# A change to a kernel

A Trainium2 kernel in raw Bass. Each change is traced through the code before it is run; then its result is given, and at the end why.

## The inputs

The reference program's inputs, by name, type and shape:

~~~text
L0_attn_x: float32 [4, 512, 256]
L0_attn_W_K: float32 [16, 128, 256]
L0_attn_W_Q: float32 [16, 128, 256]
L0_attn_W_V: float32 [16, 128, 256]
L0_attn_W_O: float32 [256, 2048]
L0_ffn_down_w: float32 [256, 128]
L0_ffn_down_b: float32 [128]
L0_ffn_up_w: float32 [128, 256]
L0_ffn_up_b: float32 [256]
L0_ffn_router_w: float32 [256, 8]
L0_ffn_router_b: float32 [8]
L0_ffn_shared_w1: float32 [128, 128]
L0_ffn_shared_b1: float32 [128]
L0_ffn_shared_w2: float32 [128, 128]
L0_ffn_shared_b2: float32 [128]
L0_ffn_core_w: float32 [256, 256]
L0_ffn_core_b: float32 [256]
L0_ffn_e0_w1: float32 [128, 128]
L0_ffn_e0_b1: float32 [128]
L0_ffn_e0_w2: float32 [128, 128]
L0_ffn_e0_b2: float32 [128]
L0_ffn_e1_w1: float32 [128, 256]
L0_ffn_e1_b1: float32 [256]
L0_ffn_e1_w2: float32 [256, 128]
L0_ffn_e1_b2: float32 [128]
L0_ffn_e2_w1: float32 [128, 384]
L0_ffn_e2_b1: float32 [384]
L0_ffn_e2_w2: float32 [384, 128]
L0_ffn_e2_b2: float32 [128]
L0_ffn_e3_w1: float32 [128, 512]
L0_ffn_e3_b1: float32 [512]
L0_ffn_e3_w2: float32 [512, 128]
L0_ffn_e3_b2: float32 [128]
L0_ffn_e4_w1: float32 [128, 128]
L0_ffn_e4_b1: float32 [128]
L0_ffn_e4_w2: float32 [128, 128]
L0_ffn_e4_b2: float32 [128]
L0_ffn_e5_w1: float32 [128, 256]
L0_ffn_e5_b1: float32 [256]
L0_ffn_e5_w2: float32 [256, 128]
L0_ffn_e5_b2: float32 [128]
L0_ffn_e6_w1: float32 [128, 384]
L0_ffn_e6_b1: float32 [384]
L0_ffn_e6_w2: float32 [384, 128]
L0_ffn_e6_b2: float32 [128]
L0_ffn_e7_w1: float32 [128, 512]
L0_ffn_e7_b1: float32 [512]
L0_ffn_e7_w2: float32 [512, 128]
L0_ffn_e7_b2: float32 [128]
L0_c: float32 [4, 256]
L0_wmod: float32 [256, 1536]
~~~

## The kernel

This version passes the check below. Parts that the changes do not touch are left out, as marked.

~~~python
from contextlib import ExitStack
import concourse.bass as bass
from concourse import mybir
F32 = mybir.dt.float32
F32R = mybir.dt.float32r
U32 = mybir.dt.uint32
ALU = mybir.AluOpType
ACT = mybir.ActivationFunctionType
AX = mybir.AxisListType
B, S, D, H, DH = 4, 512, 256, 16, 128
NU = B * H
NG = 4
HID = [128, 256, 384, 512, 128, 256, 384, 512]
NC = sum(HID) // 128
ORDER = [3, 2, 0, 1, 4, 5, 6, 7]
PLACE = [n for n, e in enumerate(ORDER) for _ in range(HID[e] // 128)]
LAG = 4
FIRST_ACC = 6
EULER = 2.718281828459045
WARM = 60, 16, 12
INV = 1.0 / float(DH) ** 0.5
BIG = 3.0e38
F_W1, F_DOWN, F_CORE, F_SH1, F_SH2, F_UP, F_RT = 0, 2560, 2816, 3328, 3456, 3584, 3840
F_END = 3856
W2_END = NC * 128
C_ID, C_MASK, C_EXM, C_IOTA, C_COST, C_RB, C_ONE, C_END = 0, 128, 640, 800, 808, 816, 824, 832
B_DOWN, B_SH1, B_B1, B_SH2, B_END = 0, 1, 2, 22, 23
P_OFF = [0, 128, 384, 768]
S_AT = [(1, 0), (2, 256), (1, 128), (0, 0)]
S_ORDER = [(1, [0, 2]), (0, [3]), (2, [1])]
T_BLK = [(0, 4), (4, 3), (8, 2), (7, 1)]
def unit(u):
    return u // 16, (u % 16) // 4, u % 4
def attention_plan():
    pre, post = {}, {}
    fill = {}
    def put(where, i, *events):
        where.setdefault(i, []).extend(events)
# ... lines 39 to 68 left out
        for ev in events:
            if ev[0] == "wh":
                loads.setdefault(i + 1, []).append(ev[1] + 2)
    for i in range(NU - 3):
        steps = list(fill.get(i, []))
        def add(*events):
            for ev in events:
                plan.append(ev)
                if steps and ev[0] in ("S", "q", "wo", "z", "v"):
                    plan.extend(steps.pop(0))
# ... lines 79 to 86 left out
        plan += post.get(i, [])
    u = NU - 1
    plan += [("S", u), ("wo", u // 2 - 2, 1), ("v", u // 2, 1), ("ex", u), ("ri", u), ("r", 0), ("rs", 0, 1),
             ("rs", 0, 2), ("pt", u - 1), ("ra",), ("wx", u // 2 - 2, 1), ("b1",), ("dn", 0), ("z", u - 2)]
    return plan + [("norm", u), ("ty", u), ("tr", u), ("z", u - 1), ("ld", 22)]
def ffn_plan():
    last = NU // 2 - 1
    at = {}
    def put(t, j, *events):
        at.setdefault((t, j), []).extend(events)
    put(0, 0, ("rs", 0, 3), ("rs", 0, 4), ("rs", 0, 5))
    put(0, 1, ("wo", last - 1, 0), ("rs", 0, 6), ("rs", 0, 7))
    put(0, 2, ("wo", last - 1, 1), ("rs", 0, 8), ("rs", 0, 9))
    put(0, 3, ("wh", 21))
    put(0, 4, ("rs", 0, 10), ("rs", 0, 11), ("rs", 0, 12))
    put(0, 5, ("rs", 0, 13), ("rs", 0, 14), ("pt", NU - 1))
    put(0, 6, ("wh", 22))
    put(0, 7, ("z", NU - 1))
    put(0, 8, ("wt", 0), ("wl", 0), ("wl", 1), ("wl", 2), ("st", 6, 0), ("st", 6, 1))
    put(0, 9, ("wo", last, 0), ("st", 6, 2), ("st", 6, 3))
    put(0, 10, ("wo", last, 1), ("wl", 3), ("nm", 6, 0))
    put(0, 11, ("nm", 6, 1), ("d0", 0))
    put(0, 12, ("d0", 1))
    put(0, 13, ("dn", 1), ("h2", 2, 0), ("d0", 2))
    put(0, 15, ("h2", 2, 1))
    for k, j in enumerate((14, 15, 15, 16)):
        put(0, j, ("st", 7, k))
    put(0, 17, ("nm", 7, 0), ("dta", 0))
    put(0, 18, ("nm", 7, 1), ("dta", 1))
    put(0, 19, ("dta", 2), ("xb", 0))
    put(0, 20, ("h2", 3, 0))
    put(1, 0, ("dt",))
    put(1, 4, ("h2", 3, 1))
    put(1, 5, ("D", 0))
    put(1, 6, ("hs", 0, 0))
    put(1, 8, ("gx", 0, 0), ("hs", 0, 1))
    put(1, 10, ("gx", 0, 1))
    for b, n in ((1, 5), (2, 23), (3, 44)):
        def at_(i, *events):
            put(*divmod(i, NC + 1), *events)
        at_(n, ("r", b))
        at_(n + 1, ("rs", b, 1), ("rs", b, 2))
        for c in range(4):
            at_(n + 2 + c, ("rp", b, c))
        late = (8, 8, 8, 9, 11, 11, 11, 14, 14, 14, 15, 15) if b == 1 else (8, 8, 8, 11, 14, 14, 14, 17, 17, 17, 18, 18)
        for k, m in enumerate(late, 3):
            at_(n + m, ("rs", b, k))
        at_(n + (21 if b > 1 else 17), ("wt", b))
    for t in range(1, B):
        late = 3 * (t == 1)
        put(t, 3, ("D", t))
        put(t, 6 + late // 3, ("o", t - 1))
        put(t, 8 + late, ("up", t - 1, 0))
        put(t, 9 + late, ("hs", t, 0))
        put(t, 10 + late, ("up", t - 1, 1))
        put(t, 11 + late, ("gx", t, 0), ("hs", t, 1))
        put(t, 13 + late, ("gx", t, 1))
        if t + 1 < B:
            put(t, 17, ("dn", t + 1))
            put(t, 19, ("xb", t))
    put(B - 1, 18, ("xb", B - 1))
    chunks = B * (NC + 1)
    plan, later = [], []
    for n in range(chunks + LAG + 1):
        m = n - LAG
        if 0 <= m < chunks and EXP_OF(m) != EXP_OF(m + 1) and EXP_OF(m) != (0, 1) or m == FIRST_ACC:
            t, e = EXP_OF(m) if m != FIRST_ACC else (0, 1)
            plan.append(("acc", t, e))
            if e and 8 * t + e + 3 < 8 * B:
                later.append(8 * t + e + 3)
        while later and ("wt", later[0] // 8) in plan and ("wl", 3) in plan:
            plan.append(("wl", later.pop(0)))
        if n < chunks:
            plan.append(("w1", n))
        if LAG <= n < chunks + LAG:
            plan.append(("w2", m))
        plan += at.get(divmod(n, NC + 1), [])
    plan += [("ug", B - 1, 0), ("ug", B - 1, 1), ("o", B - 1), ("up", B - 1, 0), ("up", B - 1, 1)]
    return plan
def EXP_OF(n):
    t, j = divmod(n, NC + 1)
    return t, (0 if j == 0 else 1 + PLACE[j - 1])
MISC = {"h": True, "q": True, "k": True, "v": True, "z": True, "wo": False, "h2": True, "r": False,
        "dn": True, "up": False, "wt": False, "D": False, "mg": False, "ms": False, "dt": False}
BY_V = (0, 1, 21, 22)
ACT_NM = ((0, 1), (1, 0), (1, 1))
OWN = [("acc", B - 1, 8)]
def build(nc, x, ct, wmod, wat, wfa, wfb, cst, bcol, b2, ub, cb, out, scr, scw):
    attention = attention_plan()
    plan = attention + ffn_plan()
    use, rd, last_of, bank_no, used_before = {}, {}, {}, {}, {}
    for n, ev in enumerate(plan):
        if ev[0] in MISC:
            use[ev] = len(use)
            free = range(5 if n < len(attention) else 2)
            bank_no[ev] = min(free, key=lambda k: use[last_of[k]] if k in last_of else -1)
            used_before[ev] = last_of.get(bank_no[ev])
            last_of[bank_no[ev]] = ev
            if MISC[ev[0]]:
                rd[ev] = len(rd)
    accs = [ev for ev in plan if ev[0] in ("acc",)]
    acc_no = {ev[1:]: n for n, ev in enumerate(accs)}
    last_chunk = {}
    first_chunk = {}
    for n in range(B * (NC + 1)):
        last_chunk[EXP_OF(n)] = n
        first_chunk.setdefault(EXP_OF(n), n)
    with ExitStack() as ctx:
        def sb(name, cols, dt=F32, parts=128):
            return ctx.enter_context(nc.sbuf_tensor(name, [parts, cols], dt))
        def sem(name):
            return ctx.enter_context(nc.semaphore(name))
        hh, hl = sb("hh", 4096, F32R), sb("hl", 4096, F32R)
        W = [sb("W0", 8192, F32R), sb("W1", 8192, F32R)]
        X = sb("X", 4096)
        tmp = sb("tmp", 1024)
        fb = sb("fb", 1024)
# ... lines 204 to 212 left out
        rs = sb("rs", 16)
# ... lines 214 to 225 left out
        with ExitStack() as att:
            def sa(name, cols, dt=F32):
                return att.enter_context(nc.sbuf_tensor(name, [128, cols], dt))
            qk = sa("qk", 2048, F32R)
            PB = sa("PB", 1280)
            pt0 = sa("pth0", 1280, F32R), sa("ptl0", 1280, F32R)
            vh, vl = sa("vh", 2048, F32R), sa("vl", 2048, F32R)
            pt1 = sa("pth1", 1280, F32R), sa("ptl1", 1280, F32R)
            pth, ptl = [pt0[0], pt1[0]], [pt0[1], pt1[1]]
            zt = sa("zt", 2048, F32R)
        ur = sb("ur", 2048, F32R)
        Gr = sb("Gr", 4096, F32R)
        G4h = sb("G4h", 512, F32R)
        gob = sb("gob", 256)
        ol, oh = sb("ol", 512, F32R), sb("oh", 512, F32R)
        wgw, G4l = sb("wgw", 512, F32R), sb("G4l", 512, F32R)
        prod = sb("prod", 1024)
        gxh, gxl = sb("gxh", 2048, F32R), sb("gxl", 2048, F32R)
        PS = [ctx.enter_context(nc.psum_tensor(f"S{n}", [128, 512], F32)) for n in range(3)]
        PT = [ctx.enter_context(nc.psum_tensor(f"T{n}", [128, 512], F32)) for n in range(2)]
        M = [ctx.enter_context(nc.psum_tensor(f"M{n}", [128, 512], F32)) for n in range(3)]
        HID_AT = PS + M[2:]
        ident = cc[:, C_ID:C_ID + 128]
        Yt = gab[:, 1024:2304]
        mask = cc[:, C_MASK:C_MASK + 512]
        s_x = [sem(f"s_x{b}") for b in range(B)]
        s_xh, s_nb = sem("s_xh"), sem("s_nb")
        s_ct, s_wm, s_wm2, s_c, s_b, s_bc, s_g, s_gb = (sem(n) for n in ("s_ct", "s_wm", "s_wm2", "s_c", "s_b", "s_bc", "s_g", "s_gb"))
        s_st = [sem("s_st0"), sem("s_st1")]
        s_wh, s_wl, s_wd, s_w1 = sem("s_wh"), sem("s_wl"), sem("s_wd"), sem("s_w1")
        s_sil, s_mod, s_mc, s_gr, s_gd = (sem(n) for n in ("s_sil", "s_mod", "s_mc", "s_gr", "s_gd"))
        mf, mh, me = sem("mf"), sem("mh"), sem("me")
        s_S, s_M, s_E, s_ty = (sem(n) for n in ("s_S", "s_M", "s_E", "s_ty"))
        s_pt = [sem("s_pt0"), sem("s_pt1")]
        s_ph, s_pl, s_pv = sem("s_ph"), sem("s_pl"), sem("s_pv")
        s_v, s_a, s_mh = sem("s_v"), sem("s_a"), sem("s_mh")
        s_ve, s_r0, s_xn = sem("s_ve"), sem("s_r0"), sem("s_xn")
        s_le, s_ra = sem("s_le"), sem("s_ra")
        s_f1, s_gh, s_gl, s_o, s_ac = (sem(n) for n in ("s_f1", "s_gh", "s_gl", "s_o", "s_ac"))
        s_y, s_hs, s_xg, s_xl = (sem(n) for n in ("s_y", "s_hs", "s_xg", "s_xl"))
        s_g0, s_gz, s_dt, s_dc = (sem(n) for n in ("s_g0", "s_gz", "s_dt", "s_dc"))
# ... lines 267 to 272 left out
        s_ws = [sem(f"s_ws{t}") for t in range(B)]
        s_wb = [sem(f"s_wb{n}") for n in range(4)]
        s_fin, s_out = sem("s_fin"), sem("s_out")
        def bank(ev):
            return (M + PT)[bank_no[ev]]
        def hi_done(eng, n):
            eng.wait_ge(s_w1, 1) if n == 1 else eng.wait_ge(s_wh, n + (n == 0))
        def lo_done(eng, n):
            if n in BY_V:
                eng.wait_ge(s_wd, 1 + BY_V.index(n))
            else:
                eng.wait_ge(s_wl, n - 1)
        def hT(b, k):
            s = slice(b * 1024 + k * 512, b * 1024 + k * 512 + 512)
            return hh[:, s], hl[:, s]
        def hTc(b, k, c):
            s = slice(b * 1024 + k * 512 + c * 128, b * 1024 + k * 512 + c * 128 + 128)
            return hh[:, s], hl[:, s]
        def wt(slot, at, n):
            return W[slot][:, at:at + n], W[slot][:, 4096 + at:4096 + at + n]
        def z_half(u, c2):
            e = u % 2
            return 2 * e + c2 if u // 2 % 2 == 0 else e + 2 * c2
        def zs(u):
            if u == NU - 2:
                both = ur[:, 1024:2048].rearrange("p (s a n) -> p s a n", s=2, a=2)
                return both[:, :, 0], both[:, :, 1]
            n, m = z_half(u, 0), z_half(u, 1)
            both = zt[:].rearrange("p (s a n) -> p s a n", s=4, a=2)[:, n:m + 1:m - n]
            return both[:, :, 0], both[:, :, 1]
        def zc(u, c2, c):
            if u == NU - 2:
                o = 1024 + c2 * 512 + 128 * c
                return ur[:, o:o + 128], ur[:, o + 256:o + 384]
            o = z_half(u, c2) * 512 + 128 * c
            return zt[:, o:o + 128], zt[:, o + 256:o + 384]
        def P_blocks(i, j0, n):
            a = P_OFF[i] + 128 * j0
            return PB[:, a:a + 128 * n].rearrange("p (j s c) -> p j c s", s=32, c=4)
        def Y_blocks(k, n):
            return Yt.rearrange("p (c k r) -> p k c r", c=4, k=10)[:, k:k + 3 * n - 2:3]
        def pt_block(t, j):
            k, n = T_BLK[j]
            return t[:].rearrange("p (b k r) -> p k b r", b=4, k=10)[:, k:k + n]
        def u_at(t):
            o = (t % 2) * 1024
            return ur[:, o:o + 512], ur[:, o + 512:o + 1024]
        def gx_at(t, k):
            o = (t % 2) * 1024 + k * 512
            return gxh[:, o:o + 512], gxl[:, o:o + 512]
        def acc_at(t):
            return stage[:, 1024 + (t % 2) * 512:1536 + (t % 2) * 512]
        def Gs(n):
            k = (n + 2) % 5
            if k == 4:
                return G4h[:], G4l[:]
            return Gr[:, k * 1024:k * 1024 + 512], Gr[:, k * 1024 + 512:k * 1024 + 1024]
        def wb_at(i):
            o = (i % 4 > 1) * 512
            return (gab if i % 4 in (0, 3) else tmp)[:, o:o + 512]
        def wT(t):
            return rows_r[0:96, (t % 2) * 512:512 + (t % 2) * 512]
        def wF(t):
            return fb[0:8, 0:512]
        def xn_at(ev):
            return stage[:, 0:1024] if ev[:2] in (("h2", 2), ("h2", 3)) else tmp[:]
        def lane(pair, a, n):
            return pair[0][:, a:a + n], pair[1][:, a:a + n]
        def piece(n):
            if n < 16:
                return wat[n // 4][:, (n % 4) * 1024:(n % 4) * 1024 + 1024], (n // 4) % 2, (n % 4) * 1024, 1024
            if n < 20:
                a = (n - 16) * 1024
                w = min(1024, F_END - a)
                return wfa[:, a:a + w], 0, a, w
            a = (n - 20) * 1024
            w = min(1024, W2_END - a)
            return wfb[:, a:a + w], 1, a, w
        def piece_after(n):
            if n < 8:
                return None
            if n < 20:
                return ("wo", 8 * (n // 4) - 9, 1)
            return (("q", NU - 1), ("k", NU - 1), ("v", NU // 2 - 1, 1))[n - 20]
# ... lines 357 to 359 left out
        def _(sp):
            def load(n):
                src, _, _, w = piece(n)
                sp.dma_start(stage[:, (n % 2) * 1024:(n % 2) * 1024 + w], src).then_inc(s_st[n % 2], 16)
            def load_x(b):
                sp.dma_start(X[:, b * 1024:b * 1024 + 1024], x[:, b * 1024:b * 1024 + 1024]).then_inc(s_x[b], 16)
            for n, done in enumerate((s_x[0], s_xh)):
                sp.dma_start(X[:, 512 * n:512 * n + 512], x[:, 512 * n:512 * n + 512]).then_inc(done, 16)
            sp.dma_start(cc[:, 0:128], cst[:, 0:128]).then_inc(s_id, 16)
            sp.dma_start(PB[:, 0:1024], wmod[:, 0:1024]).then_inc(s_wm, 16)
            load(0)
            load(1)
            sp.dma_start(cc[:, 128:], cst[:, 128:]).then_inc(s_c, 16)
            load_x(1)
            sp.dma_start(X[:, 2048:4096], wmod[:, 1024:3072]).then_inc(s_wm2, 16)
            for ev in plan:
                if ev[0] == "ms":
                    sp.wait_ge(mf, use[ev] + 1)
                    load_x(2)
                    load_x(3)
                elif ev[0] == "ld":
                    n = ev[1]
                    lo_done(sp, n - 2)
                    load(n)
                elif ev[0] == "wt":
                    t = ev[1]
                    sp.wait_ge(me, use[ev] + 1)
                    sp.dma_start(scw[8 * t:8 * t + 8, :], wF(t)).then_inc(s_ws[t], 16)
                elif ev[0] == "wl":
                    i = ev[1]
                    sp.wait_ge(s_ws[i // 8], 16)
                    if i in (0, 3):
                        sp.wait_ge(me, use[("wo", NU // 2 - 5 + 4 * (i == 3), 1)] + 1)
                    elif i < 3:
                        sp.wait_ge(mf, use[("h2", 1, 1)] + 1)
                    else:
                        sp.wait_ge(s_ac, acc_no[divmod(i - 4, 8)[0], (i - 4) % 8 + 1] + 1)
                    row = i // 8 * 8 + ORDER[i % 8]
                    sp.dma_start(wb_at(i), scw[row:row + 1, :].broadcast_to([128, 512])).then_inc(s_wb[i % 4], 16)
                elif ev[0] == "tr":
                    u = ev[1]
                    sp.wait_ge(s_ty, u + 1)
                    if u >= 2:
                        sp.wait_ge(mf, use[("z", u - 2)] + 1)
                    for b in range(4):
                        src = Yt[32 * b:32 * b + 32, :].rearrange("p (c n) -> p c n", c=4)
                        sp.dma_start(ptl[u % 2][:, 320 * b:320 * b + 320].bitcast(F32), src).then_inc(s_pt[u % 2], 16)
                elif ev == ("z", NU - 1):
                    sp.wait_ge(s_gd, 32)
                    sp.wait_ge(s_pt[1], 64 * (NU // 2))
                    flat = scr[1].rearrange("(o b) n -> o (b n)", o=1)
                    sp.dma_start(gab[:, 1024:2048], flat.broadcast_to([128, 1024])).then_inc(s_gb, 16)
                elif ev[0] == "up" and (ev[2] == 1 or ev[1] == B - 1):
                    _, t, c = ev
                    sp.wait_ge(s_fin, 2 * t + c + 1)
                    s = slice(t * 1024 + 512 * c * (t == B - 1), t * 1024 + 512 * (c + 1))
                    sp.dma_start(out[:, s], X[:, s]).then_inc(s_out, 16)
            sp.wait_ge(s_out, 16 * (B + 1))
        @block.gpsimd
        def _(pool):
            pool.memset(rs[:, 12:16], -0.5).then_inc(s_mh, 1)
            pool.memset(ebase[:], float(EULER)).then_inc(s_mh, 1)
            pool.dma_start(bc[:], bcol).then_inc(s_bc, 16)
# ... lines 423 to 428 left out
            for ev in plan:
                if ev[0] == "st" and ev[2] == 3:
                    if ln_no == 0:
                        pool.wait_ge(s_mh, 2)
                    pool.wait_ge(s_ve, ln_no + 1)
                    pool.tensor_tensor(rs[:, 4:8], rs[:, 0:4], rs[:, 12:16], ALU.pow).then_inc(s_r0, 1)
                    ln_no += 1
                if ev[0] == "mg":
                    rg, g1, g2 = fb[0:4, 0:512], gab[0:4, 0:512], gab[0:4, 512:1024]
                    pool.wait_ge(s_ob, 2)
                    pool.wait_ge(me, use[ev] + 1)
                    pool.tensor_scalar(g2, rg, 0.0, 0.5, ALU.is_ge, ALU.subtract).then_inc(s_gr, 1)
                    pool.wait_ge(s_gr, 1)
                    pool.tensor_tensor(g1, rg, g2, ALU.mult).then_inc(s_gr, 1)
# ... lines 443 to 447 left out
                    for n in range(2):
                        pool.dma_start(scr[n], fb[0:4, 256 * n:256 * n + 256]).then_inc(s_gd, 16)
                if ev[0] == "mh":
                    pool.wait_ge(s_gd, 32)
                    flat = scr[0].rearrange("(o b) n -> o (b n)", o=1)
                    pool.dma_start(gab[:, 0:1024], flat.broadcast_to([128, 1024])).then_inc(s_g, 16)
                if ev[0] == "acc" and ev[2] > 0 and ev not in OWN:
                    _, t, e = ev
                    i = 8 * t + e - 1
                    pool.wait_ge(s_ac, acc_no[(t, e)] + 1)
                    pool.wait_ge(s_pa, i) if i else None
                    pool.tensor_tensor(acc_at(t), acc_at(t), prod[:, (i % 2) * 512:(i % 2) * 512 + 512],
                                       ALU.add).then_inc(s_pa, 1)
# ... lines 461 to 467 left out
                if ev == ("wh", 1):
                    _, slot, a, w = piece(1)
                    pool.wait_ge(s_st[1], 16)
                    pool.tensor_copy(wt(slot, a, w)[0], stage[:, 1024:2048]).then_inc(s_w1, 1)
                if ev[0] == "wh" and ev[1] not in BY_V:
                    n = ev[1]
# ... lines 474 to 476 left out
                    pool.tensor_tensor(lo, stage[:, (n % 2) * 1024:(n % 2) * 1024 + w], hi.bitcast(F32),
                                       ALU.subtract).then_inc(s_wl, 1)
                if ev[0] == "wx" or ev[0] == "wo" and ("wx",) + ev[1:] not in plan:
                    _, p, c2 = ev
                    a = unit(2 * p)[1] * 1024 + c2 * 512
                    pool.wait_ge(me, use[("wo", p, c2)] + 1)
                    if p:
                        pool.wait_ge(s_y, 2 * p + c2 - 1)
                    pool.tensor_tensor(X[:, a:a + 512], X[:, a:a + 512], fb[:, c2 * 512:c2 * 512 + 512],
                                       ALU.add).then_inc(s_y, 1)
                if ev[0] == "pt":
                    u = ev[1]
                    for c in range(0 if u == NU - 2 else 2):
                        s = slice(640 * c, 640 * c + 640)
                        pool.wait_ge(s_ph, 2 * u + c + 1)
                        pool.tensor_tensor(ptl[u % 2][:, s], ptl[u % 2][:, s].bitcast(F32),
                                           pth[u % 2][:, s].bitcast(F32), ALU.subtract).then_inc(s_pl, 1)
                if ev[0] == "hs":
                    _, t, k = ev
                    pool.wait_ge(me, use[("h2", t, 1)] + 1)
                    pool.wait_ge(mf, use[("h2", 3, 1)] + 1)
                    a, l = hT(t, k)
                    pool.wait_ge(s_xg, 2 * t + k)
# ... lines 500 to 512 left out
                if ev[0] == "up" and ev[1] < B - 1:
# ... lines 514 to 516 left out
                    pool.wait_ge(me, use[ev] + 1)
                    pool.tensor_tensor(y, y, fb[:, c * 512:c * 512 + 512], ALU.add).then_inc(s_fin, 1)
        @block.scalar
        def _(act):
            act.dma_start(sil[:, 0:8], ct).then_inc(s_ct, 16)
            def exps(u, ns):
                for n in ns:
                    bk, chunks = S_ORDER[n]
                    act.wait_ge(s_M, 3 * u + n + 1)
                    if u > 0 and n == 0:
                        act.wait_ge(s_ty, u)
                    for i in chunks:
                        w = 128 * (i + 1)
                        a = S_AT[i][1]
                        ins = act.activation(PB[:, P_OFF[i]:P_OFF[i] + w], PS[bk][:, a:a + w], ACT.Exp,
                                             bias=nb[:, i:i + 1], scale=-1.0, accum_out=sm[:, i:i + 1])
                    ins.then_inc(s_E, 1)
            for ev in plan:
# ... lines 535 to 538 left out
                elif kind == "b1":
                    act.wait_ge(s_bc, 16)
                    act.activation(g0[:, 0:20], bc[:, B_B1:B_B1 + 20], ACT.Gelu).then_inc(s_g0, 1)
                elif kind == "wh" and ev[1] != 1:
                    n = ev[1]
                    _, slot, a, w = piece(n)
                    act.wait_ge(s_st[n % 2], 16 * (n // 2 + 1))
                    if piece_after(n):
                        act.wait_ge(mf, use[piece_after(n)] + 1)
                    act.copy(wt(slot, a, w)[0], stage[:, (n % 2) * 1024:(n % 2) * 1024 + w]).then_inc(s_wh, 1)
                elif kind == "nm" and ev[1:] in ACT_NM:
                    _, n, k = ev
# ... lines 551 to 559 left out
                elif kind in ("h", "h2"):
# ... lines 561 to 566 left out
                    scale = modt[:, o + 8 + 4 * k + b:o + 9 + 4 * k + b]
                    act.activation(hT(b, k)[0], bank(ev)[:], ACT.Identity, bias=bias, scale=scale).then_inc(mh, 1)
                    act.activation(bank(ev)[:], bank(ev)[:], ACT.Identity, bias=bias, scale=scale).then_inc(s_v, 1)
                elif kind == "norm":
                    u = ev[1]
# ... lines 572 to 602 left out
                elif kind == "dn":
                    t = ev[1]
                    act.wait_ge(mf, use[ev] + 1)
                    if t:
                        act.wait_ge(me, use[("dn", t - 1)] + 1)
                    act.activation(u_at(t)[0], bank(ev)[:], ACT.Gelu,
                                   bias=bc[:, B_DOWN:B_DOWN + 1]).then_inc(mh, 1)
                    act.activation(bank(ev)[:], bank(ev)[:], ACT.Gelu,
                                   bias=bc[:, B_DOWN:B_DOWN + 1]).then_inc(s_v, 1)
                elif kind == "gx":
                    _, t, k = ev
                    act.wait_ge(s_xl, 2 * t + k)
                    if t >= 2:
                        act.wait_ge(mf, use[("up", t - 2, 1)] + 1)
                    act.wait_ge(s_hs, 2 * t + k + 1)
                    act.activation(stage[:, 512:1024], stage[:, 0:512], ACT.Gelu).then_inc(s_v, 1)
                    act.activation(gx_at(t, k)[0], stage[:, 0:512], ACT.Gelu).then_inc(s_xg, 1)
                elif kind == "w1":
                    n = ev[1]
                    t, j = divmod(n, NC + 1)
                    bias = bc[:, B_SH1:B_SH1 + 1] if j == 0 else bc[:, B_B1 + j - 1:B_B1 + j]
                    if n == 3:
                        act.wait_ge(s_ty, NU)
                    act.wait_ge(s_f1, n + 1)
                    act.activation(Gs(n)[0], HID_AT[n % 4][:], ACT.Gelu, bias=bias).then_inc(s_gh, 1)
                    act.activation(HID_AT[n % 4][:], HID_AT[n % 4][:], ACT.Gelu, bias=bias).then_inc(s_v, 1)
        @block.tensor
        def _(pe):
            def mm3(o, lhs, rhs, start, stop, **kw):
                pe.matmul(o, lhs[0], rhs[0], start=start, stop=False, **kw)
                pe.matmul(o, lhs[0], rhs[1], start=False, stop=False, **kw)
                return pe.matmul(o, lhs[1], rhs[0], start=False, stop=stop, **kw)
            pe.wait_ge(s_z, 1)
            def warm(n):
                for _ in range(n):
                    pe.matmul(PT[0][:, 0:128], Dz[:], Dz[:], start=True, stop=True)
            warm(WARM[0])
            ln_no = 0
            for ev in plan:
# ... lines 642 to 718 left out
                elif kind == "z":
# ... lines 720 to 725 left out
                    else:
                        pe.wait_ge(s_pl, 2 * u + 2 - 2 * (u > NU - 2))
                    for j in range(4):
                        ins = mm3(o[:, 128 * j:512], (vh[:, va + 256 * j:va + 256 * j + 128],
# ... lines 730 to 743 left out
                elif kind == "r":
                    b = ev[1]
                    lo_done(pe, 19)
                    pe.wait_ge(me, use[("h2", b, 1)] + 1)
                    both = W[0][:].rearrange("p (a n) -> p a n", a=2)
                    for c in range(4):
# ... lines 750 to 755 left out
                elif kind == "dn":
                    t = ev[1]
                    lo_done(pe, 19)
                    pe.wait_ge(me, use[("h2", t, 1)] + 1)
                    for k in range(2):
                        ins = mm3(o[:], wt(0, F_DOWN + 128 * k, 128), hT(t, k), k == 0, k == 1)
                    ins.then_inc(mf, 1)
                elif kind == "w1":
                    n = ev[1]
                    t, j = divmod(n, NC + 1)
                    if j == 0:
                        pe.wait_ge(me, use[("dn", t)] + 1)
                    if n >= 4:
                        pe.wait_ge(s_gl, n - 3)
                    elif n == 3:
                        pe.wait_ge(me, use[last_of[2]] + 1)
                    else:
                        pe.wait_ge(s_E, 3 * NU)
                    a = F_SH1 if j == 0 else F_W1 + 128 * (j - 1)
                    mm3(HID_AT[n % 4][:], wt(0, a, 128), u_at(t), True, True).then_inc(s_f1, 1)
                elif kind == "w2":
                    n = ev[1]
                    t, j = divmod(n, NC + 1)
                    X_ = acc_no[EXP_OF(n)]
                    first, last = first_chunk[EXP_OF(n)] == n, last_chunk[EXP_OF(n)] == n
                    pe.wait_ge(s_gl, n + 1)
                    if t == 0 and j and (j - 1) % 8 == 0:
                        lo_done(pe, 20 + (j - 1) // 8)
                    if first:
                        pe.wait_ge(s_ac, X_ - 1) if X_ >= 2 else pe.wait_ge(me, use[last_of[3 + X_]] + 1)
                    w = wt(0, F_SH2, 128) if j == 0 else wt(1, 128 * (j - 1), 128)
                    ins = mm3(PT[X_ % 2][:], w, Gs(n), first, last)
                    if last:
                        ins.then_inc(s_o, 1)
                elif kind == "dta":
# ... lines 791 to 801 left out
                elif kind == "dt":
                    pe.wait_ge(s_dc, 1)
                    pe.matmul(o[0:8, 256:384], cc[0:48, C_ONE:C_ONE + 8], bx[:], start=True, stop=True).then_inc(mf, 1)
                elif kind == "wt":
                    t = ev[1]
# ... lines 807 to 811 left out
                elif kind == "D":
                    t = ev[1]
                    pe.wait_ge(me, use[("wt", t)] + 1)
                    pe.wait_ge(me, use[("dt",)] + 1)
                    pe.matmul(o[:], Dm[:], wT(t), start=True, stop=True).then_inc(mf, 1)
                elif kind == "ug":
                    _, t, c2 = ev
                    o = bank(("up", t, c2))
                    pe.wait_ge(me, use[used_before[("up", t, c2)]] + 1)
                    pe.wait_ge(s_xl, 2 * t + 2)
                    for c in range(2):
# ... lines 823 to 826 left out
                elif kind == "up":
                    _, t, c2 = ev
                    pe.wait_ge(s_xl, 2 * t + 2)
                    for c in range(2):
                        cx = 2 * c2 + c
                        oo = o[:, 256 * c:256 * c + 256]
                        for k in range(2 if t < B - 1 else 0):
                            mm3(oo, lane(gx_at(t, k), 128 * cx, 128), wt(0, F_CORE + 256 * k, 256), k == 0, False)
                        pe.wait_ge(s_oc, t + 1 + (c2 if t == B - 1 else 0))
                        ins = mm3(oo, lane((oh, ol), 128 * cx, 128), wt(0, F_UP, 256), False, c == 1 or t < B - 1)
                    ins.then_inc(mf, 1)
        @block.vector
        def _(v):
            chain = [0]
            s_l = ctx.enter_context(nc.semaphore("s_l"))
            def link(ins):
                chain[0] += 1
                ins.then_inc(s_l, 1)
                v.wait_ge(s_l, chain[0])
            def bcast(ap, shape):
                return ap.broadcast_to(shape)
            def per(ap):
                return bcast(ap.rearrange("p (a n) -> p a n", n=1), [128, 4, 8])
            def router(ev, b, k):
# ... lines 851 to 905 left out
                if b:
                    v.wait_ge(mf, use[("wt", b - 1)] + 1)
                link(v.tensor_copy(o4[:, :, 0:2, 0:8], w4.broadcast_to([128, 4, 2, 8])))
                return v.tensor_tensor(o4[:, :, 2:3, 0:8], w4, o4[:, :, 0:1, 0:8].bitcast(F32), ALU.subtract)
            def silu():
                v.wait_ge(s_ct, 16)
                v.wait_ge(s_sil, 1)
                link(v.tensor_scalar(sil[:, 16:24], sil[:, 8:16], 1.0, None, ALU.add))
                link(v.reciprocal(sil[:, 16:24], sil[:, 16:24]))
                v.tensor_tensor(sil[:, 16:24], sil[:, 16:24], sil[:, 0:8], ALU.mult).then_inc(s_sil, 1)
            xv = 0
            for ev in plan:
# ... lines 918 to 920 left out
                elif kind == "mod":
                    v.wait_ge(s_mod, 1)
                    v.tensor_copy(modt[:, 0:8], PS[0][:, 0:8])
                    v.tensor_scalar(modt[:, 8:16], PS[0][:, 8:16], 1.0, None, ALU.add).then_inc(s_mc, 1)
                elif kind == "mg":
                    v.wait_ge(s_b, 48)
                    v.wait_ge(s_bc, 16)
                    v.tensor_tensor(oub[:], oub[:], gab[:, 0:256], ALU.add).then_inc(s_ob, 1)
                    v.tensor_scalar(bc[:, B_SH2:B_SH2 + 1], bc[:, B_SH2:B_SH2 + 1], 0.1, None, ALU.mult).then_inc(s_ob, 1)
                    v.wait_ge(mf, use[ev] + 1)
                    v.tensor_copy(fb[0:4, 0:512], bank(ev)[0:4, :]).then_inc(me, 1)
                elif kind == "ms":
                    v.wait_ge(mf, use[ev] + 1)
                    v.tensor_copy(modt[:, 16:24], bank(ev)[:, 0:8])
                    v.tensor_scalar(modt[:, 24:32], bank(ev)[:, 8:16], 1.0, None, ALU.add).then_inc(me, 1)
                elif kind == "wh" and ev[1] in BY_V:
                    n = ev[1]
# ... lines 938 to 944 left out
                elif kind == "st":
                    _, n, k = ev
                    b = n % B
                    if k == 0:
                        if n < B:
                            v.wait_ge(s_x[b], 16)
                        else:
                            v.wait_ge(s_y, 2 * (25 + 2 * b) + 2)
                        if n:
                            v.wait_ge(s_xn, 2 * n)
# ... lines 955 to 965 left out
                    else:
                        v.wait_ge(s_st_, 3 * n + 3)
                        v.tensor_scalar(rs[:, 0:4], mv[:, 1:8:2], 1e-5, None, ALU.add).then_inc(s_ve, 1)
                elif kind == "nb":
                    n = ev[1]
# ... lines 971 to 987 left out
                elif kind in ("h", "h2"):
# ... lines 989 to 991 left out
                    v.wait_ge(mh, rd[ev] + 1)
                    v.wait_ge(s_v, xv)
                    v.tensor_tensor(lo, bank(ev)[:], hi.bitcast(F32), ALU.subtract).then_inc(me, 1)
                elif kind in ("q", "k", "v", "z"):
                    v.wait_ge(mh, rd[ev] + 1)
# ... lines 997 to 1006 left out
                    src = bank(ev)[:].rearrange("p (s n) -> p s n", s=2) if kind == "z" else bank(ev)[:]
                    v.tensor_tensor(lo, src, hi.bitcast(F32), ALU.subtract).then_inc(me, 1)
                    if ev == ("z", NU - 3):
                        v.tensor_scalar(wgw[:, 0:384], cc[:, 0:384], 0.0, None, ALU.mult)
# ... lines 1011 to 1032 left out
                elif kind == "ty":
# ... lines 1034 to 1041 left out
                    v.transpose(Y_blocks(7, 1), P_blocks(3, 3, 1)).then_inc(s_ty, 1)
                elif ev == ("pt", NU - 2):
                    for c in range(2):
                        s = slice(640 * c, 640 * c + 640)
                        v.wait_ge(s_ph, 2 * NU - 3 + c)
                        v.tensor_tensor(ptl[0][:, s], ptl[0][:, s].bitcast(F32), pth[0][:, s].bitcast(F32),
                                        ALU.subtract).then_inc(s_pv, 1)
                elif kind == "wo":
                    _, p, c2 = ev
                    b = unit(2 * p)[1]
                    v.wait_ge(mf, use[ev] + 1)
                    if p:
                        v.wait_ge(s_y, 2 * p + c2 - 1)
                    if p == 0:
                        v.wait_ge(s_g, 16)
                    if p == NU // 2 - 1:
                        v.wait_ge(s_ws[0], 16)
                    ga = gab[:, b * 256:b * 256 + 256].rearrange("p (a n) -> p a n", a=1)
                    v.tensor_tensor(fb[:, c2 * 512:c2 * 512 + 512].rearrange("p (a n) -> p a n", a=2),
                                    bank(ev)[:].rearrange("p (a n) -> p a n", a=2), bcast(ga, [128, 2, 256]),
                                    ALU.mult).then_inc(me, 1)
                elif kind in ("r", "rs"):
                    b, k = ev[1], (0 if kind == "r" else ev[2])
                    if k:
                        v.wait_ge(s_rt, 15 * b + k)
                    router(ev, b, k).then_inc(s_rt, 1)
                elif kind == "d0":
                    k = ev[1]
                    gz = g0[:, 20:180].rearrange("p (a n) -> p a n", n=8)
# ... lines 1071 to 1079 left out
                    else:
                        v.wait_ge(s_d0, 2)
                        v.tensor_tensor(z3[:, :, 8:16], gz, z3[:, :, 0:8].bitcast(F32), ALU.subtract).then_inc(s_gz, 1)
                elif kind == "dta" and ev[1] == 2:
                    o = bank(("dt",))
                    v.wait_ge(s_dt, 1)
                    dx = bx[32:48, :]
                    link(v.tensor_copy(dx, o[0:16, 0:128]))
                    v.tensor_tensor(dx, o[0:16, 128:256], dx, ALU.add).then_inc(s_dc, 1)
                elif kind == "dt":
                    o = bank(ev)
                    v.wait_ge(mf, use[ev] + 1)
                    link(v.tensor_copy(Dm[0:8, :], o[0:8, 256:384]))
                    v.tensor_copy(Dm[64:72, :], o[0:8, 256:384])
                    v.tensor_tensor(Dm[32:40, :], o[0:8, 256:384], Dm[0:8, :].bitcast(F32), ALU.subtract).then_inc(me, 1)
                elif kind == "wt":
                    v.wait_ge(mf, use[ev] + 1)
                    if ev[1] == 0:
                        v.wait_ge(s_y, 2 * (NU // 2 - 2) + 1)
                    else:
                        v.wait_ge(s_ws[ev[1] - 1], 16)
                    if ev[1] >= 2:
                        v.wait_ge(mf, use[("D", ev[1] - 2)] + 1)
                        v.wait_ge(s_fin, 2 * ev[1] - 3)
                    o = bank(ev)
                    link(v.tensor_copy(wT(ev[1]), o[0:96, :]))
                    v.tensor_tensor(wF(ev[1]), o[0:8, :], wT(ev[1])[64:72, :].bitcast(F32), ALU.add).then_inc(me, 1)
                elif kind == "D":
                    t = ev[1]
                    if t == 0:
                        v.wait_ge(s_pa, 8)
                        v.wait_ge(mf, use[ev] + 1)
                        v.tensor_tensor(acc_at(t), acc_at(t), bank(ev)[:], ALU.add).then_inc(me, 1)
                    else:
                        v.wait_ge(mf, use[ev] + 1)
                        if t >= 2:
                            v.wait_ge(s_oc, t - 1)
                        v.tensor_scalar(acc_at(t), bank(ev)[:], bc[:, B_SH2:B_SH2 + 1], None, ALU.add).then_inc(me, 1)
                elif kind == "acc" and ev not in OWN:
                    _, t, e = ev
                    n = acc_no[(t, e)]
# ... lines 1121 to 1151 left out
                elif kind == "o":
# ... lines 1153 to 1158 left out
                    link(v.tensor_copy(oh[:], acc_at(t)))
                    v.tensor_tensor(ol[:], acc_at(t), oh[:].bitcast(F32), ALU.subtract).then_inc(s_oc, 1)
                elif kind == "dn":
                    v.wait_ge(mh, rd[ev] + 1)
                    xv += 1
                    v.wait_ge(s_v, xv)
                    hi, lo = u_at(ev[1])
                    v.tensor_tensor(lo, bank(ev)[:], hi.bitcast(F32), ALU.subtract).then_inc(me, 1)
                elif kind == "gx":
                    _, t, k = ev
                    xv += 1
                    v.wait_ge(s_xg, 2 * t + k + 1)
                    v.wait_ge(s_v, xv)
                    hi, lo = gx_at(t, k)
                    v.tensor_tensor(lo, stage[:, 512:1024], hi.bitcast(F32), ALU.subtract).then_inc(s_xl, 1)
                elif kind == "w1":
                    n = ev[1]
                    xv += 1
                    v.wait_ge(s_gh, n + 1)
                    v.wait_ge(s_v, xv)
                    hi, lo = Gs(n)
                    v.tensor_tensor(lo, HID_AT[n % 4][:], hi.bitcast(F32), ALU.subtract).then_inc(s_gl, 1)
                elif kind == "up":
                    _, t, c2 = ev
                    v.wait_ge(mf, use[ev] + 1)
                    if c2 == 0 and t < B - 1:
                        v.wait_ge(s_ws[t + 1], 16)
                    if t:
                        v.wait_ge(s_fin, 2 * t - 1 + c2)
                    elif c2 == 0:
                        v.wait_ge(s_gb, 16)
                    fbuf = fb[:, 512 * c2:512 * c2 + 512]
                    f = fbuf.rearrange("p (a n) -> p a n", a=2)
                    g = gab[:, 1024 + t * 256:1280 + t * 256].rearrange("p (a n) -> p a n", a=1)
                    v.tensor_tensor(f, bank(ev)[:].rearrange("p (a n) -> p a n", a=2), bcast(g, [128, 2, 256]),
                                    ALU.mult).then_inc(me, 1)
                    if t == B - 1:
                        v.wait_ge(me, use[ev] + 1)
                        v.wait_ge(s_xb, 2 * t + 2)
                        y = X[:, t * 1024 + c2 * 512:t * 1024 + c2 * 512 + 512]
                        v.tensor_tensor(y, y, fbuf, ALU.add).then_inc(s_fin, 1)
def kernel(**inputs):
    import numpy as np
    import concourse.bacc as bacc
    from concourse.bass_utils import run_bass_kernel_spmd
    A = {k: np.asarray(v) for k, v in inputs.items()}
    f = "L0_ffn_"
    def rowsplit(w):
        k = w.shape[0] // 128
        return w.reshape(k, 128, -1).transpose(1, 0, 2).reshape(128, -1)
    def perhead(w):
        return w.reshape(4, 4, 128, 2, 128).transpose(0, 4, 3, 1, 2).reshape(4, 128, 1024)
    wo = A["L0_attn_W_O"].reshape(256, 4, 4, 128).transpose(1, 3, 2, 0).reshape(4, 128, 1024)
# ... lines 1212 to 1228 left out
    cst[32:48, C_ONE:C_ONE + 8] = np.tile(np.eye(8), (2, 1))
# ... lines 1230 to 1241 left out
    for name, a in ins.items():
        arrays["in_" + name] = np.ascontiguousarray(a)
        aps[name] = nc.dram_tensor("in_" + name, a.shape, F32, kind="ExternalInput").ap()
    out = nc.dram_tensor("out_0", (128, 4096), F32, kind="ExternalOutput").ap()
    scr = nc.dram_tensor("scr", (2, 4, 256), F32, kind="Internal").ap()
    scw = nc.dram_tensor("scw", (8 * B, 512), F32, kind="Internal").ap()
# ... lines 1248 to 1252 left out
~~~

## The check

Each version is built for the chip and then run in the instruction-level simulator with its race detector on. The run must end, and the outputs must be finite and agree with the reference within bounds. A version can fail by a data race, a semaphore race, a deadlock, NaN or inf, wrong values, a read of memory that it has not written, or a refusal by the build. The simulator fills memory that was never written with NaN and refuses most reads of bytes that still belong to an earlier tile.

## Change 1, to the kernel above

~~~diff
--- before.py
+++ after.py
@@ -14,7 +14,7 @@
 NC = sum(HID) // 128
 ORDER = [3, 2, 0, 1, 4, 5, 6, 7]
 PLACE = [n for n, e in enumerate(ORDER) for _ in range(HID[e] // 128)]
-LAG = 4
+LAG = 3
 FIRST_ACC = 6
 EULER = 2.718281828459045
 WARM = 60, 16, 12
@@ -96,13 +96,11 @@
         at.setdefault((t, j), []).extend(events)
     put(0, 0, ("rs", 0, 3), ("rs", 0, 4), ("rs", 0, 5))
     put(0, 1, ("wo", last - 1, 0), ("rs", 0, 6), ("rs", 0, 7))
-    put(0, 2, ("wo", last - 1, 1), ("rs", 0, 8), ("rs", 0, 9))
-    put(0, 3, ("wh", 21))
+    put(0, 2, ("wo", last - 1, 1), ("rs", 0, 8), ("rs", 0, 9), ("wh", 21))
     put(0, 4, ("rs", 0, 10), ("rs", 0, 11), ("rs", 0, 12))
     put(0, 5, ("rs", 0, 13), ("rs", 0, 14), ("pt", NU - 1))
     put(0, 6, ("wh", 22))
-    put(0, 7, ("z", NU - 1))
-    put(0, 8, ("wt", 0), ("wl", 0), ("wl", 1), ("wl", 2), ("st", 6, 0), ("st", 6, 1))
+    put(0, 8, ("wt", 0), ("wl", 0), ("wl", 1), ("wl", 2), ("z", NU - 1), ("st", 6, 0), ("st", 6, 1))
     put(0, 9, ("wo", last, 0), ("st", 6, 2), ("st", 6, 3))
     put(0, 10, ("wo", last, 1), ("wl", 3), ("nm", 6, 0))
     put(0, 11, ("nm", 6, 1), ("d0", 0))
@@ -116,11 +114,11 @@
     put(0, 19, ("dta", 2), ("xb", 0))
     put(0, 20, ("h2", 3, 0))
     put(1, 0, ("dt",))
-    put(1, 4, ("h2", 3, 1))
-    put(1, 5, ("D", 0))
-    put(1, 6, ("hs", 0, 0))
-    put(1, 8, ("gx", 0, 0), ("hs", 0, 1))
-    put(1, 10, ("gx", 0, 1))
+    put(1, 3, ("h2", 3, 1))
+    put(1, 4, ("D", 0))
+    put(1, 5, ("hs", 0, 0))
+    put(1, 7, ("gx", 0, 0), ("hs", 0, 1))
+    put(1, 9, ("gx", 0, 1))
     for b, n in ((1, 5), (2, 23), (3, 44)):
         def at_(i, *events):
             put(*divmod(i, NC + 1), *events)
@@ -128,13 +126,13 @@
         at_(n + 1, ("rs", b, 1), ("rs", b, 2))
         for c in range(4):
             at_(n + 2 + c, ("rp", b, c))
-        late = (8, 8, 8, 9, 11, 11, 11, 14, 14, 14, 15, 15) if b == 1 else (8, 8, 8, 11, 14, 14, 14, 17, 17, 17, 18, 18)
+        late = (8, 8, 8, 9, 11, 11, 11, 14, 14, 14, 14, 15) if b == 1 else (8, 8, 8, 11, 13, 13, 13, 16, 16, 16, 17, 17)
         for k, m in enumerate(late, 3):
             at_(n + m, ("rs", b, k))
-        at_(n + (21 if b > 1 else 17), ("wt", b))
+        at_(n + (20 if b > 1 else 16), ("wt", b))
     for t in range(1, B):
         late = 3 * (t == 1)
-        put(t, 3, ("D", t))
+        put(t, 2, ("D", t))
         put(t, 6 + late // 3, ("o", t - 1))
         put(t, 8 + late, ("up", t - 1, 0))
         put(t, 9 + late, ("hs", t, 0))
@@ -149,8 +147,13 @@
     plan, later = [], []
     for n in range(chunks + LAG + 1):
         m = n - LAG
-        if 0 <= m < chunks and EXP_OF(m) != EXP_OF(m + 1) and EXP_OF(m) != (0, 1) or m == FIRST_ACC:
-            t, e = EXP_OF(m) if m != FIRST_ACC else (0, 1)
+        ends = EXP_OF(m) if 0 <= m < chunks and EXP_OF(m) != EXP_OF(m + 1) else None
+        if m == FIRST_ACC + 1:
+            ends = (0, 1)
+        elif ends == (0, 1):
+            ends = None
+        two = [ends, (0, 2)] if m == FIRST_ACC + 1 and EXP_OF(m) != EXP_OF(m + 1) else [ends]
+        for t, e in [p for p in two if p]:
             plan.append(("acc", t, e))
             if e and 8 * t + e + 3 < 8 * B:
                 later.append(8 * t + e + 3)
@@ -178,7 +181,7 @@
     for n, ev in enumerate(plan):
         if ev[0] in MISC:
             use[ev] = len(use)
-            free = range(5 if n < len(attention) else 2)
+            free = range(5 if n < len(attention) else 3)
             bank_no[ev] = min(free, key=lambda k: use[last_of[k]] if k in last_of else -1)
             used_before[ev] = last_of.get(bank_no[ev])
             last_of[bank_no[ev]] = ev
@@ -235,16 +238,16 @@
             zt = sa("zt", 2048, F32R)
         ur = sb("ur", 2048, F32R)
         Gr = sb("Gr", 4096, F32R)
-        G4h = sb("G4h", 512, F32R)
+        wf = sb("wf", 1024)
         gob = sb("gob", 256)
-        ol, oh = sb("ol", 512, F32R), sb("oh", 512, F32R)
-        wgw, G4l = sb("wgw", 512, F32R), sb("G4l", 512, F32R)
+        ol = sb("ol", 512, F32R)
+        wgw = sb("wgw", 512, F32R)
+        oh = sb("oh", 512, F32R)
         prod = sb("prod", 1024)
         gxh, gxl = sb("gxh", 2048, F32R), sb("gxl", 2048, F32R)
         PS = [ctx.enter_context(nc.psum_tensor(f"S{n}", [128, 512], F32)) for n in range(3)]
         PT = [ctx.enter_context(nc.psum_tensor(f"T{n}", [128, 512], F32)) for n in range(2)]
         M = [ctx.enter_context(nc.psum_tensor(f"M{n}", [128, 512], F32)) for n in range(3)]
-        HID_AT = PS + M[2:]
         ident = cc[:, C_ID:C_ID + 128]
         Yt = gab[:, 1024:2304]
         mask = cc[:, C_MASK:C_MASK + 512]
@@ -323,17 +326,15 @@
         def acc_at(t):
             return stage[:, 1024 + (t % 2) * 512:1536 + (t % 2) * 512]
         def Gs(n):
-            k = (n + 2) % 5
-            if k == 4:
-                return G4h[:], G4l[:]
-            return Gr[:, k * 1024:k * 1024 + 512], Gr[:, k * 1024 + 512:k * 1024 + 1024]
+            o = (n + 2) % 4 * 1024
+            return Gr[:, o:o + 512], Gr[:, o + 512:o + 1024]
         def wb_at(i):
             o = (i % 4 > 1) * 512
             return (gab if i % 4 in (0, 3) else tmp)[:, o:o + 512]
         def wT(t):
             return rows_r[0:96, (t % 2) * 512:512 + (t % 2) * 512]
         def wF(t):
-            return fb[0:8, 0:512]
+            return wf[0:8, (t % 2) * 512:512 + (t % 2) * 512]
         def xn_at(ev):
             return stage[:, 0:1024] if ev[:2] in (("h2", 2), ("h2", 3)) else tmp[:]
         def lane(pair, a, n):
@@ -621,11 +622,11 @@
                     n = ev[1]
                     t, j = divmod(n, NC + 1)
                     bias = bc[:, B_SH1:B_SH1 + 1] if j == 0 else bc[:, B_B1 + j - 1:B_B1 + j]
-                    if n == 3:
+                    if n == 2:
                         act.wait_ge(s_ty, NU)
                     act.wait_ge(s_f1, n + 1)
-                    act.activation(Gs(n)[0], HID_AT[n % 4][:], ACT.Gelu, bias=bias).then_inc(s_gh, 1)
-                    act.activation(HID_AT[n % 4][:], HID_AT[n % 4][:], ACT.Gelu, bias=bias).then_inc(s_v, 1)
+                    act.activation(Gs(n)[0], PS[n % 3][:], ACT.Gelu, bias=bias).then_inc(s_gh, 1)
+                    act.activation(PS[n % 3][:], PS[n % 3][:], ACT.Gelu, bias=bias).then_inc(s_v, 1)
         @block.tensor
         def _(pe):
             def mm3(o, lhs, rhs, start, stop, **kw):
@@ -765,14 +766,12 @@
                     t, j = divmod(n, NC + 1)
                     if j == 0:
                         pe.wait_ge(me, use[("dn", t)] + 1)
-                    if n >= 4:
-                        pe.wait_ge(s_gl, n - 3)
-                    elif n == 3:
-                        pe.wait_ge(me, use[last_of[2]] + 1)
+                    if n >= 3:
+                        pe.wait_ge(s_gl, n - 2)
                     else:
                         pe.wait_ge(s_E, 3 * NU)
                     a = F_SH1 if j == 0 else F_W1 + 128 * (j - 1)
-                    mm3(HID_AT[n % 4][:], wt(0, a, 128), u_at(t), True, True).then_inc(s_f1, 1)
+                    mm3(PS[n % 3][:], wt(0, a, 128), u_at(t), True, True).then_inc(s_f1, 1)
                 elif kind == "w2":
                     n = ev[1]
                     t, j = divmod(n, NC + 1)
@@ -1054,8 +1053,6 @@
                         v.wait_ge(s_y, 2 * p + c2 - 1)
                     if p == 0:
                         v.wait_ge(s_g, 16)
-                    if p == NU // 2 - 1:
-                        v.wait_ge(s_ws[0], 16)
                     ga = gab[:, b * 256:b * 256 + 256].rearrange("p (a n) -> p a n", a=1)
                     v.tensor_tensor(fb[:, c2 * 512:c2 * 512 + 512].rearrange("p (a n) -> p a n", a=2),
                                     bank(ev)[:].rearrange("p (a n) -> p a n", a=2), bcast(ga, [128, 2, 256]),
@@ -1095,12 +1092,10 @@
                 elif kind == "wt":
                     v.wait_ge(mf, use[ev] + 1)
                     if ev[1] == 0:
-                        v.wait_ge(s_y, 2 * (NU // 2 - 2) + 1)
-                    else:
-                        v.wait_ge(s_ws[ev[1] - 1], 16)
-                    if ev[1] >= 2:
+                        v.wait_ge(s_gd, 32)
+                    elif ev[1] >= 2:
+                        v.wait_ge(s_ws[ev[1] - 2], 16)
                         v.wait_ge(mf, use[("D", ev[1] - 2)] + 1)
-                        v.wait_ge(s_fin, 2 * ev[1] - 3)
                     o = bank(ev)
                     link(v.tensor_copy(wT(ev[1]), o[0:96, :]))
                     v.tensor_tensor(wF(ev[1]), o[0:8, :], wT(ev[1])[64:72, :].bitcast(F32), ALU.add).then_inc(me, 1)
@@ -1177,12 +1172,10 @@
                     v.wait_ge(s_gh, n + 1)
                     v.wait_ge(s_v, xv)
                     hi, lo = Gs(n)
-                    v.tensor_tensor(lo, HID_AT[n % 4][:], hi.bitcast(F32), ALU.subtract).then_inc(s_gl, 1)
+                    v.tensor_tensor(lo, PS[n % 3][:], hi.bitcast(F32), ALU.subtract).then_inc(s_gl, 1)
                 elif kind == "up":
                     _, t, c2 = ev
                     v.wait_ge(mf, use[ev] + 1)
-                    if c2 == 0 and t < B - 1:
-                        v.wait_ge(s_ws[t + 1], 16)
                     if t:
                         v.wait_ge(s_fin, 2 * t - 1 + c2)
                     elif c2 == 0:
~~~

### Trace

1. Hunks in order.
 - `LAG` 4→3.
 - `wh 21` moves to (0,2); `z NU-1` moves behind `wt 0` and `wl 0..2` at (0,8).
 - `h2 3,1`, `D 0`, `hs` and `gx` of t=0 move one chunk earlier; late `rs` and `wt b` move earlier; `D t` moves to (t,2).
 - The acc placement is rewritten around `FIRST_ACC + 1`.
 - MISC gets three FFN banks (M[0..2]); `HID_AT` goes, and w1 uses `PS[n % 3]`.
 - G4h and G4l go, `wf` arrives, and gob, ol and oh move.
 - `Gs` has four slots; `wF` leaves fb for wf, two slots.
 - act waits `s_ty` at n=2; PE waits `s_gl, n - 2`.
 - The `s_ws` waits of `wo` and `up` go, and those of `wt` change.

2. Does Gs reuse race with w2? Gs(n) shares a slot with Gs(n-4). Iteration n-1 issues w1 n-1 then w2 n-4, and w1 n follows. The activation waits `s_f1, n + 1`. The Trainium skill's tensor page says matmuls start and complete in program order, so that count means w2 n-4 is finished. At n=4 that is w2 0, at n=83 w2 79. Closed.

3. Is PS[n%3] overwritten early? w1 3 waits s_gl 1, the lo of chunk 0; w1 83 waits 81, the lo of chunk 80. That lo on DVE is the last reader. n=0..2 wait `s_E, 3 * NU`, all exps. Closed. M[2] now belongs only to MISC, so the removed `last_of[2]` wait has no user.

4. Overlay columns, counted from qk.
 - Attention: qk 0-2048, PB 2048-3328, pth0 -4608, ptl0 -5888, vh -7936, vl -9984, pth1 -11264, ptl1 -12544, zt -14592.
 - New FFN: ur 0-2048, Gr -6144, wf -7168, gob -7424, ol -7936, wgw -8448, oh -8960, prod -9984, gxh -12032, gxl -14080.
 - The total is unchanged: wf's 1024 replaces G4h and G4l.

5. Gs on the old tiles: n=0 takes 4096-5120 and n=1 5120-6144, as before. n=2 now takes 2048-3072, inside PB, instead of G4h. PB's last reader is the DVE transpose of unit 63, which increments s_ty, and act waits `s_ty, NU` at n=2. n=3 takes 3072-4096, PB and pth0. pth0 is last read by z 62, whose mf act has consumed by plan order. Closed.

6. Does wf overwrite V while z 63 still needs it? wF(0) is 6144-6656, vh columns 256-768. The old G4h sat on exactly these columns and was written at w1 2, before z 63 at (0,7). The line that sets `va` is left out, but the passing version's write there means z 63 does not read them. z 62's mf→mh chain precedes wt 0 on DVE. wF(1) is vh 768-1280, possibly live for z 63, but wt 1 is at (1,0), after DVE has waited mh for z 63. Closed.

7. gob moves from vh 768-1024 to 1280-1536, possibly live until z 63. Its writer is left out. It belongs to the FFN output side with `xb 0` at (0,19); Pool has by then waited me for `("wo", last, 0)`, later in me order than z 63. No printed line shows an earlier write. ol and oh are written at `o`, from (1,7). prod is first used by acc(0,1), iteration 10, after z 63's lo on DVE. Closed as far as printed.

8. wf and the DMA: wt 2 waits `s_ws[0]` 16 and D 0's mf; wt 3 waits s_ws[1]. Each has its own semaphore, and 16 is the full count, so slot reuse is ordered. wt 0 and wt 1 are first writes.

9. Removed fb waits: fb no longer holds wF, so `wo` needs only s_y, and it keeps `2 * p + c2 - 1`. Does `up 0` lack a wait on Pool's read at wo 31? DVE's `st 7` waits s_y 2*31+2 = 64 at (0,14), before up(0,0) at (1,11). Closed.

10. Acc placement: PLACE puts expert 1 at j 1-4, expert 2 at 5-7, expert 3 at 8. m=0 gives acc(0,0) at n=3, after wh 21's lo at (0,2), so stage 1024:1536 is free. m=4 gives None. m=7 gives `two = [(0,1),(0,2)]` at n=10, and m=8 gives acc(0,3) at n=11. The last is m=83, (3,8). No acc is lost or doubled.

11. Deadlock at n=10? acc(0,1) needs s_o 2 (w2 4, iteration 7) and wb 0, whose wl was queued at (0,8). acc(0,2) needs w2 7; PE reaches it after w1 10, which waits s_gl 8, already given. w2 5 waits s_ac 1; w2 8 waits s_ac 2, acc(0,1). wl 3 waits wo 31,1's me; SP has nothing before it that waits for a later acc. wl 4 and 5 come at n=11. Closed.

12. z after wt 0: PE runs wt 0 then z, DVE likewise, and act only z. SP does wt, wl, then the gab load, used by `up` and probably xb. No cycle; `use` is renumbered from the plan.

13. Banks: dt now takes the bank of h2 2,0 by least-recent use (h2 2,0; h2 2,1; h2 3,0; dt). The early `dta` at (0,17) follows h2 2,0's (0,13), and h2 3,0 at (0,20) takes another bank. ug's two banks differ. PT is excluded from FFN MISC, so `last_of[3 + X_]` is still the attention user.

14. D t against acc(t,0): acc(1,0) is m=21, n=24, before w1 24; D 1 ends iteration 23. wt 2 at 43 precedes D 2 at 44, and wt 3 at 64 precedes D 3 at 65. wt 2 follows the last rs at 40.

15. One new order: at (1,2) and (2,2), `D` now comes after `r b` but before `rs b,1` and `rs b,2`, which it used to follow. me is cumulative, so r's increment must come in step k=0. The `router` lines are left out; nothing printed contradicts that.

16. D 0 at (1,4) waits s_pa 8. Pool's acc(0,8) is at n=23, before hs at (1,5), so Pool is not held. hs waits mf of h2 3,1, at (1,3). Closed.

17. No printed line yields a fault. The riskiest new access is wF(0) and wF(1) on vh, closed by plan order after z and by the `s_ws[ev[1] - 2]` wait. The remaining risk is in the unseen router step (step 15) and gob's writer. The forecast is a pass.

Verdict before the run: it passes the check (chance of passing: 73 in 100).

### Result

The version passed the check. It also gave the right result on a Trainium2 chip.

## Why change 1 passed

A near version failed with a data race:

~~~text
RaceCondition: Single-core race (core 0)
WRITE(wf) without proper synchronization with prior op READ(vl) which is PE instruction #4048, but this WRITE is only synchronized with PE instructions through #4045.
Prior Instruction I-8376 :  PE Matmult out=[dt.float32@M2_set:[[512, 128], [1, 512]]] in=[dt.float32r@pth1_set:[[1280, 128], [32, 4], [320, 4], [1, 32]], dt.float32r@vl_set+1152:[[2048, 128], [1, 128]]] start_tensor_calc=False stop_tensor_calc=False tile_size=(128, 128) tile_position=(0, 0) 
[cut]
~~~

From that version to this one:

~~~diff
--- before.py
+++ after.py
@@ -239,9 +239,10 @@
         ur = sb("ur", 2048, F32R)
         Gr = sb("Gr", 4096, F32R)
+        wf = sb("wf", 1024)
         gob = sb("gob", 256)
-        ol, oh = sb("ol", 512, F32R), sb("oh", 512, F32R)
+        ol = sb("ol", 512, F32R)
+        wgw = sb("wgw", 512, F32R)
+        oh = sb("oh", 512, F32R)
         prod = sb("prod", 1024)
-        wgw = sb("wgw", 512, F32R)
-        wf = sb("wf", 1024)
         gxh, gxl = sb("gxh", 2048, F32R), sb("gxl", 2048, F32R)
         PS = [ctx.enter_context(nc.psum_tensor(f"S{n}", [128, 512], F32)) for n in range(3)]
~~~

The riskiest point is `wf`: `wt 0` now precedes `z NU-1` at (0,8), so DVE fills `wF(0)` while PE may still be reading V for unit 63.

Counted in declaration order, the near version puts `wf` at columns 8960-9984, which is `vl` 1024-2048. `wF(0)` is then `vl` 1024-1536. The message names a PE read of `vl_set+1152`, 128 wide, with `pth1`: inside that range, and PE #4048 lies beyond #4045, the last one the write is synchronized with. The reader is likely z of unit 63, since `pth1` belongs to odd units.

Moving `wf = sb("wf", 1024)` directly behind `Gr` gives 6144-7168, or `vh` 256-1280. `wF(0)` takes `vh` 256-768. If unit 63 reads at 1152 plus 256 per block, as the message suggests (`va` is left out), it does not touch those columns; z 62 has finished. `wF(1)`, `vh` 768-1280, does meet 1152-1280, but `wt 1` runs at (1,0), after DVE has waited `mh` for z 63. `prod` now covers `vl` 1024-2048 and is first used after z 63.

The rule, from the message: an overlay write must be ordered after PE's last read of the columns it covers. The chip run also gave the right result.

The trace in hindsight. The forecast was right, and step 6 decided it with z 62, the old G4h columns and (1,0) for `wt 1`. Step 17 is false in "closed by plan order after z" for `wF(0)`: `wt 0` stands before z 63, so disjoint columns protect it there, and `s_ws[ev[1] - 2]` is waited on only from `wt 2`. The other recounted numbers hold, among them 9984 for the end of `prod` and acc(0,1) at n=10. Step 6 inferred the V columns from the passing kernel because `va` is left out; steps 7, 13 and 15 rested on left-out lines. The pass settles the doubts on gob's writer and the `r` and `D` order for this simulated version.

To carry over. When a buffer laid over dead attention tiles moves and its writer is moved ahead of a late reader, compute the exact columns of each slot and compare them with what that reader still needs.
